# Transformer block: biased attention beside a gated MLP with spline-generated weights

A Trainium2 kernel in Tile, and a series of changes to it. Each change is traced through the code, then its result is given.

For each of four batches the kernel normalizes the input and runs attention in groups of four heads. Meanwhile it expands spline control points into the weight tables `wT` and `dRM`. Attention output plus the residual goes to `mid` in DRAM, for the last batch in the `P` steps of the first plan; the attention pools are closed before the plans, and the MLP runs by the step lists in `plans`, which overlap one batch's gate and up products with the previous batch's down product. In the down product PE accumulates into four banks `sums[b]`, first from `inner` and `lone` and then from the running sums `u`, which VectorE and GpSimd build out of the banks `own[b]`. The framework derives semaphore waits from tile accesses, and a tile takes over a slot only after the earlier owner's accesses have ended.

## The inputs

The reference program's inputs, by name, type and shape:

~~~text
L0_attn_x: float32 [4, 512, 512]
L0_attn_Wq: float32 [512, 512]
L0_attn_bq: float32 [512]
L0_attn_Wk: float32 [512, 512]
L0_attn_bk: float32 [512]
L0_attn_Wv: float32 [512, 512]
L0_attn_bv: float32 [512]
L0_attn_Wo: float32 [512, 512]
L0_attn_bo: float32 [512]
L0_ffn_gate_cp: float32 [8134]
L0_ffn_up_cp: float32 [8134]
L0_ffn_down_cp: float32 [8134]
~~~

## The kernel

This version passes the check below. Parts that the changes do not touch are left out, as marked.

~~~python
import math
from collections import deque
from contextlib import ExitStack
import numpy as np
import concourse.bass as bass
import concourse.tile as tile
from concourse import mybir
from concourse.masks import make_identity
from concourse._compat import with_exitstack
F32 = mybir.dt.float32
I32 = mybir.dt.int32
AF = mybir.ActivationFunctionType
ALU = mybir.AluOpType
PSUM = bass.MemoryType.PSUM
P = 128
B, S, D, H = 4, 512, 512, 16
HD = D // H
INTER = 2048
EPS = 1e-5
NB = D // P
NTT = B * NB
NG = 4
NHG = H // NG
NEG = -3.0e38
LAG = 3
BIG = 3.4e38
SLOPES = [2.0 ** (-8.0 / H * (h + 1)) for h in range(H)]
NSAMP = INTER * D
NCTRL = max(16, int(NSAMP / 128.9))
GRID = np.linspace(0.0, NCTRL - 1.0, NSAMP, dtype=np.float64)
SEG = np.clip(np.floor(GRID).astype(np.int64), 0, NCTRL - 2)
NCG = 8
NCD = 20
NRT = INTER // P
Q32 = 32
ND = 64
NE = 8
NX = 9 + 4
NW, NW4 = 11, 4
NST = NW4 + 1
LINKS = [(0, 0), (2, 1), (1, 0), (2, 2), (1, 1), (3, 2), (4, 3), (3, 3)]
def control_parts(rows, cols, nc):
    seg = SEG.reshape(rows, cols)
    f = GRID.reshape(rows, cols) - seg
# ... lines 45 to 58 left out
    return phi, rel, points
def first_knots(rows, cols):
    start = GRID.reshape(rows, cols)[:, 0]
    return (np.floor(start) + 1.0 - start) / (GRID[1] - GRID[0])
def pieces(rel, knot, rows):
    late = (np.ptp(knot[rows]) > 64.0) & (knot[rows] < 64.0)
    return rel[rows] - late[:, None]
def mixed(piece):
    return np.nonzero(piece.max(axis=0) != piece.min(axis=0))[0]
def cubics(samples):
    s = np.asarray(samples, np.float64)
    half = max(0.5 * np.ptp(s), 1.0)
    v = np.vander((s - s.mean()) / half, min(4, len(s)), increasing=True)
    return np.linalg.qr(v)[0]
def runs(samples):
    s = np.sort(np.asarray(samples, np.int64))
    return np.split(s, np.nonzero(np.diff(s) != 1)[0] + 1) if len(s) else []
def matched(options, room):
    owner = {}
    def place(i, seen):
        for slot in ((r, k) for r in options[i] for k in range(room[r])):
            if slot not in seen:
                seen.add(slot)
                if slot not in owner or place(owner[slot], seen):
                    owner[slot] = i
                    return True
        return False
# ... lines 86 to 91 left out
def down_groups(rel):
    knot = first_knots(D, INTER)
    groups = np.argsort(knot, kind="stable").reshape(NE, D // NE)
    eighth = np.full(INTER, -1)
    for e in range(NE):
        m = mixed(pieces(rel, knot, groups[e]))
        assert (eighth[m] < 0).all()
        eighth[m] = e
    near = [set(eighth[max(s - 1, 0) : s + 2].tolist()) - {-1} for s in range(INTER)]
    near = [[int(e)] if e >= 0 else sorted(n) for e, n in zip(eighth, near)]
    return groups, near
# ... lines 103 to 147 left out
def window(g, w):
    return min(max(8 * g + 129 * w - 1, 0), D - NW)
# ... lines 150 to 180 left out
def down_tables(groups, eighth, alone, order):
# ... lines 182 to 209 left out
    chains.sort(key=np.mean)
    spot, homes, left = {}, [], len(alone)
    for chain in chains:
        first = max(int(chain[0] * Q32 / INTER), max(spot.values(), default=-1) + 1)
        first = min(first, Q32 - left)
        left -= len(chain)
        homes.append((*place[chain[0]], len(chain), first))
        spot.update((i, first + n) for n, i in enumerate(chain))
    parts = np.zeros((D, NCD, NX, Q32))
    for e, g in enumerate(groups):
        r, half = (e, 1) if e < NB else (NE - 1 - e, 0)
        for a in range(NRT // 2):
            mine = order[2 * a + half, r * Q32 : (r + 1) * Q32]
            parts[g, :, a] = phi[g][:, :, mine]
        for s, k in spot.items():
            if eighth[s] != e:
                parts[g, :, NRT // 2, k] = phi[g][:, :, s]
        for j in range(ND // 4):
            at = np.nonzero(period == j)[0]
            for side, there in enumerate(((eighth > e) & (period == j), (eighth < e) & (period == j))):
                there[alone] = False
                if not there.any():
                    continue
                piece = j + 1 - side
                f = grid[g][:, at] - (seg[g] + piece)
                f2, f3 = f * f, f * f * f
                for k, h in enumerate(
                    (
                        0.5 * (-f + 2.0 * f2 - f3),
# ... lines 239 to 242 left out
                ):
                    both = parts[g, piece + k, 9 + 2 * side : 11 + 2 * side]
                    both[:, :, 2 * j : 2 * j + 2] = (h @ cubic[j]).reshape(-1, 2, 2)
                    parts[g, piece + k, 9 + 2 * side : 11 + 2 * side] = both
    rows = np.stack([np.concatenate([groups[NE - 1 - r], groups[r]]) for r in range(NB)])
    table, ranges = [], []
    for c in range(NCD):
        a = parts[rows, c]
        hit = np.nonzero(a.any(axis=(0, 1, 2)))[0]
        lo, hi = int(hit[0]), int(hit[-1]) + 1
# ... lines 253 to 255 left out
def query_scales():
    s = np.zeros((P, NHG), np.float32)
    for h in range(H):
        s[(h % NG) * HD : (h % NG + 1) * HD, h // NG] = 1.0 / math.sqrt(HD) / SLOPES[h]
    return s
def single(a):
    return np.ascontiguousarray(a.astype(np.float32))
# ... lines 263 to 268 left out
HORDER = _rows.reshape(-1)
COEF = single(_coef.transpose(2, 1, 0, 3))
STRETCH, BASIS, DOWN = single(_stretch), single(_basis), single(_down)
QSCALE = query_scales()
def in_order(tc):
    last = {}
    for ins in list(tc.nc.cur_bb.bb.instructions):
        if ins.engine == mybir.EngineType.SP:
            continue
        if ins.engine in last:
            tc.add_manual_dep(
                ins,
                last[ins.engine],
                mybir.DependencyInfo(mybir.DependencyClass.NoSync, mybir.DependencyReason.DATA),
                reason="in order",
            )
        last[ins.engine] = ins.name
@with_exitstack
def block_kernel(
    ctx: ExitStack,
    tc: tile.TileContext,
    xT: bass.AP,
    cols: bass.AP,
    Wo: bass.AP,
    xp: bass.AP,
# ... lines 294 to 303 left out
):
    nc = tc.nc
    xpf = xp.rearrange("b s d -> (b s) d")
    keep = ctx.enter_context(tc.tile_pool(name="keep", bufs=1))
    dram = ctx.enter_context(tc.tile_pool(name="dram", bufs=1, space=bass.MemoryType.DRAM))
    mid = [dram.tile([P, S], F32, name=f"mid{j}") for j in range(NTT)]
    xnT = {}
    samples = [dram.tile([D + Q32, S], F32, name=f"samples{b}") for b in range(B)]
    moments = [dram.tile([NRT * 4 * NST, S], F32, name=f"moments{b}") for b in range(B)]
    feat = {0: keep.tile([P, 2, NB, S], F32, name="feat")}
    wT = keep.tile([P, NB, 4, P], F32, name="wT")
    dRM = keep.tile([P, NRT * P], F32, name="dRM")
    NR = (NRT // 2 + 1) * P
    dR = dRM[:, :NR].rearrange("p (a n) -> p a n", n=P)
    dM = dRM[:, NR : NR + NB * P].rearrange("p (r n) -> p r n", n=P)
    edge = [keep.tile([P, S], F32, name=f"edge{k}") for k in range(2)]
    lone = [keep.tile([P, S], F32, name=f"lone{k}") for k in range(2)]
    basist = keep.tile([P, NRT, ND], F32, name="basist")
    gpt = keep.tile([P, 2, NRT, NCG], F32, name="gpt")
    dpt = keep.tile([P, NB, NCD], F32, name="dpt")
    stretcht = keep.tile([P, len(LINKS), NRT * 4], F32, name="stretcht")
    ident = keep.tile([P, P], F32, name="ident")
    make_identity(nc, ident)
    wp = ctx.enter_context(tc.tile_pool(name="woset", bufs=1))
    xpp = ctx.enter_context(tc.tile_pool(name="xp", bufs=1))
    ctp = ctx.enter_context(tc.tile_pool(name="ctxT", bufs=1))
    xtp = ctx.enter_context(tc.tile_pool(name="xt", bufs=3))
    wsb = {}
    def load_w(name, w, pool):
        wsb[name] = pool.tile([P, NB, D], F32, name=f"w{name}")
        nc.sync.dma_start(out=wsb[name], in_=w.rearrange("(c p) d -> p c d", p=P))
    bcol = wp.tile([P, 5, NHG], F32, name="bcol")
    bocol, qs = bcol[:, 3], bcol[:, 4]
    bqs = wp.tile([P, NHG], F32, name="bqs")
    dist = wp.tile([P, S], F32, name="dist")
    wd = wp.tile([P, NB * S], F32, name="wd")
    wdr = wd[:, : NB * NX * Q32].rearrange("p (r t x) -> p r t x", r=NB, x=Q32)
    ctxT = {}
    def proj(b, r, pool, tag):
        xt = []
        def load():
            xt.append(xtp.tile([P, S], F32, name="xt"))
            nc.sync.dma_start(out=xt[0], in_=xT[b, r * P : (r + 1) * P, :])
        def go():
            ps = pool.tile([P, S], F32, name=tag)
            for c in range(NB):
                nc.tensor.matmul(
                    ps,
                    lhsT=wsb["o"][:, c, r * P : (r + 1) * P],
# ... lines 353 to 356 left out
            nc.vector.scalar_tensor_tensor(
                xt[0], ps, bocol[:, r : r + 1], xt[0], ALU.add, ALU.add
            )
            nc.sync.dma_start(out=mid[b * NB + r], in_=xt[0])
        return [load, go]
    def keep_samples(b):
        nc.sync.dma_start(out=samples[b][:D].rearrange("(c p) s -> p c s", p=P), in_=xnT[b])
    def stretch_moments(b):
        banks = [ps_m.tile([P, S], F32, name="mm") for _ in range(3)]
        place = {0: (0, 0), 2: (0, 1), 1: (1, 0), 3: (1, 1), 4: (2, 0)}
        seen = set()
        for x, (s, q) in enumerate(LINKS):
            k, half = place[s]
            nc.tensor.matmul(
                banks[k][half * 64 : (half + 1) * 64, :],
                lhsT=stretcht[:, x, :],
                rhs=xnT[b][:, q, :],
                start=(s not in seen),
                stop=(s in seen or s in (0, NST - 1)),
            )
            seen.add(s)
        rows = moments[b].rearrange("(m s) d -> s m d", s=NST)
        for k, ps in enumerate(banks):
            n = 64 if k == 2 else P
            o = xtp.tile([P, S], F32, name="out", bufs=2)
            if k == 1:
                nc.scalar.copy(o[:n], ps[:n])
            else:
                nc.vector.tensor_copy(o[:n], ps[:n])
            for s, (at, half) in place.items():
                if at == k:
                    nc.sync.dma_start(out=rows[s], in_=o[half * 64 : (half + 1) * 64])
    def load_feat(b):
        for j in range(NB):
            for w in range(NW4):
                to = feat[b][j * Q32 + w % 2 * NW : j * Q32 + (w % 2 + 1) * NW, w // 2]
                at = [window(NB * q + j, w) for q in range(NB)]
                lo, hi = 0, NB
                if at[1] - at[0] != Q32:
                    lo = 1
                if at[3] - at[2] != Q32:
                    hi = NB - 1
                for q in [*range(lo), *range(hi, NB)]:
                    nc.sync.dma_start(out=to[:, q], in_=samples[b][at[q] : at[q] + NW])
                rows = samples[b][at[lo] : at[lo] + (hi - lo) * Q32]
                nc.sync.dma_start(
                    out=to[:, lo:hi], in_=rows.rearrange("(q r) d -> r q d", r=Q32)[:NW]
                )
            rows = moments[b].rearrange("(q r) d -> r q d", q=NB)
            for part in range(2):
                nc.sync.dma_start(
                    out=feat[b][j * Q32 + 2 * NW : (j + 1) * Q32, part],
                    in_=rows[(2 * j + part) * 2 * NST : (2 * j + part + 1) * 2 * NST],
                )
    with ExitStack() as att:
        spl = att.enter_context(tc.tile_pool(name="spl", bufs=2))
        attw = att.enter_context(tc.tile_pool(name="attw", bufs=1))
        qkp = att.enter_context(tc.tile_pool(name="qk", bufs=2))
        vp = att.enter_context(tc.tile_pool(name="v", bufs=2))
        sp = att.enter_context(tc.tile_pool(name="soft", bufs=1))
        tp = att.enter_context(tc.tile_pool(name="turn", bufs=1))
        stat = att.enter_context(tc.tile_pool(name="stat", bufs=4))
        ps_s = att.enter_context(tc.tile_pool(name="ps_s", bufs=NG, space=PSUM))
        ps_c = att.enter_context(tc.tile_pool(name="ps_c", bufs=1, space=PSUM))
        ps_m = att.enter_context(tc.tile_pool(name="ps_m", bufs=3, space=PSUM))
        xpt = {}
        def load_x(b):
            xpt[b] = xpp.tile([P, NB, D], F32, name="xp")
            for t in range(NB):
                r = (b * NB + t) * P
                nc.sync.dma_start(out=xpt[b][:, t], in_=xpf[r : r + P, :])
        for k in range(2):
            nc.gpsimd.memset(lone[k], 0.0)
            nc.gpsimd.memset(edge[k], 0.0)
        load_x(0)
        load_w("v", Wvp, attw)
        nc.sync.dma_start(out=bcol, in_=cols)
        load_w("q", Wqp, attw)
        load_w("k", Wkp, attw)
        nc.sync.dma_start(out=gpt, in_=rowpts)
        nc.sync.dma_start(out=dpt, in_=downpts)
        nc.sync.dma_start(out=stretcht, in_=stretch)
        nc.sync.dma_start(out=basist, in_=basis)
        nc.gpsimd.iota(
            dist,
            pattern=[[1, S]],
            base=1 - S,
            channel_multiplier=0,
            allow_small_or_imprecise_dtypes=True,
        )
        nc.gpsimd.affine_select(
            out=dist[:, S - P :],
            in_=dist[:, S - P :],
# ... lines 450 to 455 left out
        def row_weight_steps():
            w2 = dRM.rearrange("p (w t x) -> p w t x", w=2, x=2 * Q32)
            size = NRT * 2 * Q32
            spare = [
                feat[0].rearrange("p h c s -> p (h c s)")[:, k * size : (k + 1) * size]
                for k in range(3)
            ]
            temps = [wd[:, :size], wd[:, size : 2 * size]]
            shaped = lambda a: a.rearrange("p (t x) -> p t x", x=2 * Q32)
            tabs = {}
            def load(c):
                def go():
                    tabs[c] = shaped(spare[c % 3])
                    nc.sync.dma_start(out=tabs[c], in_=coef[c])
                return go
            def term(c, w):
                tmp = w2[:, w] if c == 0 else shaped(temps[w])
                def times():
                    g = gpt[:, w, :, c : c + 1].to_broadcast([P, NRT, 2 * Q32])
                    nc.vector.tensor_tensor(tmp, tabs[c], g, ALU.mult)
                def plus():
                    nc.vector.tensor_tensor(w2[:, w], w2[:, w], tmp, ALU.add)
                return [times, plus] if c else [times]
            def turn_rows(q):
                def go():
                    ps = ps_m.tile([P, 4, P], F32, name="mm")
                    for w in range(2):
                        for part in range(2):
                            for k in range(NB):
                                nc.tensor.matmul(
                                    ps[k * Q32 : (k + 1) * Q32, 2 * w + part, :],
                                    lhsT=w2[:, w, NB * q + k, part * Q32 : (part + 1) * Q32],
                                    rhs=ident,
                                    start=True,
                                    stop=True,
                                )
                    nc.scalar.copy(wT[:, q], ps)
                return go
            steps = [(0.0, load(0)), (0.0, load(1))]
            for c in range(NCG):
                if c + 2 < NCG:
                    steps.append((0.0, load(c + 2)))
                for w in range(2):
                    steps += [(1.2, half) for half in term(c, w)]
            return steps, [(1.0, turn_rows(q)) for q in range(NB)]
        offsets = np.cumsum([0] + [NX * (hi - lo) for lo, hi in DOWN_RANGES])
        PER = 2
        widest = int(max(offsets[c + PER] - offsets[c] for c in range(0, NCD, PER)))
        def down_steps():
            tabs = {}
            def clear():
                nc.gpsimd.memset(wd, 0.0)
            def load(r, c):
                def go():
                    lo, hi = int(offsets[c]), int(offsets[c + PER])
                    tabs[r, c] = spl.tile([P, widest], F32, name="tab")
                    nc.sync.dma_start(out=tabs[r, c][:, : hi - lo], in_=downtab[r, :, lo:hi])
                return go
            def term(r, c):
                def go():
# ... lines 516 to 519 left out
                    nc.vector.scalar_tensor_tensor(
# ... lines 521 to 524 left out
                        ALU.mult,
                        ALU.add,
                    )
                return go
            def turn_values(pairs):
                def go():
                    ps = ps_m.tile([P, NB, P], F32, name="mm")
                    for k, a in enumerate(pairs):
                        for r in range(NB):
                            nc.tensor.matmul(
                                ps[r * Q32 : (r + 1) * Q32, k, :],
                                lhsT=wdr[:, r, a],
                                rhs=ident,
                                start=True,
                                stop=True,
                            )
                    nc.scalar.copy(dR[:, pairs[0] : pairs[-1] + 1], ps[:, : len(pairs)])
                return go
            def turn_moments():
                ps = ps_m.tile([P, NB, P], F32, name="mm")
                for r in range(NB):
                    m = wdr[:, r, NRT // 2 + 1 :].rearrange("p t x -> p (t x)")
                    nc.tensor.matmul(ps[:, r, :], lhsT=m, rhs=ident, start=True, stop=True)
                nc.scalar.copy(dM, ps)
# ... lines 549 to 556 left out
        mean = wp.tile([P, NTT, 2], F32, name="mean")
        rstd = wp.tile([P, NTT], F32, name="rstd")
        variance, ready = {}, {}
        def stat_steps(b):
            r = rstd[:, b * NB : (b + 1) * NB]
            def moments_of(t):
                st = stat.tile([P, 6], F32, name="st")
                nc.vector.bn_stats(st, xpt[b][:, t])
                nc.vector.bn_aggr(mean[:, b * NB + t], st)
            def guess():
                variance[b] = var = stat.tile([P, NB], F32, name="var")
                nc.vector.tensor_scalar_add(var, mean[:, b * NB : (b + 1) * NB, 1], EPS)
                nc.vector.tensor_scalar(
                    r.bitcast(I32), var.bitcast(I32), -0.5, float(0x5F3759DF), ALU.mult, ALU.add
                )
            def better():
                nw = stat.tile([P, NB], F32, name="nw")
                nc.vector.tensor_tensor(nw, r, r, ALU.mult)
                nc.vector.tensor_tensor(nw, nw, variance[b], ALU.mult)
                nc.vector.tensor_scalar(nw, nw, -0.5, 1.5, ALU.mult, ALU.add)
                nc.vector.tensor_tensor(r, r, nw, ALU.mult)
            return [lambda t=t: moments_of(t) for t in range(NB)] + [guess] + 4 * [better]
        def first_stats(t0):
            r = rstd[:, t0 : t0 + 2]
            def moments_of(t):
                st = stat.tile([P, 6], F32, name="st")
                nc.vector.bn_stats(st, xpt[0][:, t])
                nc.vector.bn_aggr(mean[:, t], st)
            def root():
                variance[t0] = var = stat.tile([P, NB], F32, name="var")[:, :2]
                nc.vector.tensor_scalar_add(var, mean[:, t0 : t0 + 2, 1], EPS)
                nc.scalar.activation(r, var, AF.Sqrt)
            def better():
                inv = stat.tile([P, NB], F32, name="inv")[:, :2]
                nc.vector.reciprocal(inv, r)
                nw = stat.tile([P, NB], F32, name="nw")[:, :2]
                nc.vector.tensor_tensor(nw, inv, inv, ALU.mult)
                nc.vector.tensor_tensor(nw, nw, variance[t0], ALU.mult)
                nc.vector.tensor_scalar(nw, nw, -0.5, 1.5, ALU.mult, ALU.add)
                nc.vector.tensor_tensor(r, inv, nw, ALU.mult)
            return lambda: moments_of(t0), lambda: moments_of(t0 + 1), root, better
        def norm(b, t):
            def go():
                j = b * NB + t
                xn = tp.tile([P, D], F32, name="xn", bufs=2)
                ready[b, t] = xn
                nc.vector.tensor_scalar(
                    xn,
                    xpt[b][:, t],
                    mean[:, j, 0:1],
                    rstd[:, j : j + 1],
                    ALU.subtract,
                    ALU.mult,
                )
            def turn_it():
                xn = ready.pop((b, t))
                if t == 0:
                    xnT[b] = xtp.tile([P, NB, S], F32, name="xnT", bufs=2)
                ps = ps_m.tile([P, NB, P], F32, name="mm")
                for cb in range(NB):
                    nc.tensor.transpose(ps[:, cb, :], xn[:, cb * P : (cb + 1) * P], ident)
                nc.scalar.copy(xnT[b][:, :, t * P : (t + 1) * P], ps)
            return go, turn_it
        qk, vals = {}, {}
        def project(name, b, hg):
            def go():
                ps = ps_m.tile([P, S], F32, name="mm")
# ... lines 624 to 631 left out
                o = qkp.tile([P, S], F32, name=f"{name}T")
# ... lines 633 to 639 left out
        def value(b, t):
            def go():
                if t == 0:
                    vals[b] = vp.tile([P, NB, D], F32, name="v")
                ps = ps_m.tile([P, D], F32, name="mm")
# ... lines 645 to 656 left out
        def scores(u):
            b, hg, i = u
            nk = (i + 1) * P
            if i != 1:
                banks[b, hg] = [ps_s.tile([P, S], F32, name="s") for _ in range(NG)]
# ... lines 662 to 673 left out
            p = sp.tile([P, NG, nk], F32, name=f"p{i}")
            low = stat.tile([P, NG], F32, name="low")
            total = stat.tile([P, NG], F32, name="sum")
# ... lines 677 to 688 left out
        def exponentials(u, heads):
            p, low, total = soft[u]
            nk = (u[2] + 1) * P
            for j in heads:
                nc.scalar.activation(
                    p[:, j, :nk],
                    p[:, j, :nk],
                    AF.Exp,
                    bias=low[:, j : j + 1],
                    scale=-1.0,
                    accum_out=total[:, j : j + 1],
                )
        def normalize(u):
            p, _, total = soft[u]
            nk = (u[2] + 1) * P
            inv = stat.tile([P, NG], F32, name="inv")
            nc.vector.reciprocal(inv, total)
            for j in range(NG):
                nc.gpsimd.tensor_scalar(
                    p[:, j, :nk], p[:, j, :nk], inv[:, j : j + 1], 1.0, ALU.mult, ALU.mult
                )
        def turn(u, c):
            b, hg, i = u
            if i == c:
                pT[b, hg, c] = tp.tile([P, NG, (NB - c) * P], F32, name=f"pT{c}")
            p = soft[u][0]
            ps = ps_m.tile([P, NG, P], F32, name="mm")
# ... lines 716 to 722 left out
        def values(b, hg):
            ps = ps_c.tile([P, S], F32, name="c")
            for c in range(NB):
                w = pT.pop((b, hg, c))
                for j in range(NG):
                    nc.tensor.matmul(
                        ps[j * HD : (j + 1) * HD, c * P :],
                        lhsT=vals[b][:, c, hg * P + j * HD : hg * P + (j + 1) * HD],
                        rhs=w[:, j, :],
                        start=(c == 0),
                        stop=(c == NB - 1),
                    )
            if hg == 0:
                if b == B - 1:
                    ctxT[b] = wd.rearrange("p (c s) -> p c s", c=NB)
                else:
                    ctxT[b] = ctp.tile([P, NB, S], F32, name="ctxT")
            def keep_it():
                nc.scalar.activation(
                    ctxT[b][:, hg], ps, AF.Identity, bias=bcol[:, 2, hg : hg + 1]
                )
            return keep_it
# ... lines 745 to 747 left out
        def project_out(b, spots):
            for r, n in enumerate(spots):
                load, go = proj(b, r, ps_m, "mm")
                items[n - 2].append(load)
                (early if n % NB == NB - 1 else items)[n].append(go)
        for b in range(B):
            at = 4 * NHG * b
# ... lines 755 to 759 left out
            if b == 0:
                items[0].pop()
                items[0], items[1] = items[1], []
                for n, t in ((1, 1), (2, 2), (3, 3)):
                    items[n].append(value(0, t))
            elif b < B - 1:
                project_out(b - 1, [at + n for n in (4, 5, 6, 7)])
            else:
                project_out(b - 1, [at + n for n in (4, 6, 13, 14)])
            if b + 1 < B:
# ... lines 770 to 773 left out
                for n, t in ((10, 0), (11, 1), (14, 2), (15, 3)):
                    items[at + n].append(value(b + 1, t))
                for n, step in zip((1, 2, 3, 4, 5, 5, 6, 6, 7), stat_steps(b + 1)):
                    small[at + n].append(step)
                if b + 2 < B:
# ... lines 779 to 784 left out
        (row_terms, row_turns), down = row_weight_steps(), down_steps()
        weights = deque(row_terms + down[:3] + row_turns + down[3:])
        warm = ps_m.tile([P, NB, P], F32, name="mm")
        for k in range(16):
            nc.tensor.matmul(warm[:, k % NB, :], lhsT=ident, rhs=ident, start=True, stop=True)
        one, two = first_stats(0), first_stats(2)
        for step in (*one[:3], two[0], one[3]):
            step()
        norms = [norm(0, t) for t in range(NB)]
# ... lines 794 to 810 left out
        def some_weights(us):
            while weights and us > 0.0:
                cost, step = weights.popleft()
                step()
                us -= cost
        for n in range(len(units) + LAG):
            u = units[n] if n < len(units) else None
            old = units[n - LAG] if n >= LAG else None
            if 0 <= n - 1 < len(units):
                normalize(units[n - 1])
            if u:
                scores(u)
            for step in early[n]:
                step()
            keep_it = None
            if n % NB == NB - 1 and n >= NB + LAG:
                g = n // NB - 1
# ... lines 828 to 830 left out
                exponentials(u, range(NG - 1, NG))
            turns = list(range(old[2] + 1)) if old else []
            for c in turns[:1]:
                turn(old, c)
            if u and not keep_it:
                exponentials(u, range(2))
            for c in turns[1:2]:
                turn(old, c)
            if u and not keep_it:
                exponentials(u, range(2, NG))
            budget = 0.0 if n < NB else (2.4, 2.4, 1.2, 2.4)[n % NB] - 0.6 * len(small[n])
            some_weights(0.5 * budget)
            for step in items[n]:
                step()
            for c in turns[2:]:
                turn(old, c)
            for step in small[n]:
                step()
            some_weights(0.5 * budget)
            if old:
                soft.pop(old)
        assert not weights
        values(B - 1, NHG - 1)()
    featp = ctx.enter_context(tc.tile_pool(name="feat", bufs=1))
    midp = ctx.enter_context(tc.tile_pool(name="midp", bufs=NB))
    actp = ctx.enter_context(tc.tile_pool(name="actp", bufs=NB + 1))
    madep = ctx.enter_context(tc.tile_pool(name="made", bufs=NB))
    intp = ctx.enter_context(tc.tile_pool(name="intp", bufs=6 * NB))
    ps_g = ctx.enter_context(tc.tile_pool(name="ps_g", bufs=NB, space=PSUM))
    ps_o = ctx.enter_context(tc.tile_pool(name="ps_o", bufs=NB, space=PSUM))
    def product(b, q, w, pool, tag):
        ps = [pool.tile([P, S], F32, name=tag) for _ in range(NB)]
        for part in range(2):
            for k in range(NB):
                rows = slice(k * Q32, (k + 1) * Q32)
                nc.tensor.matmul(
                    ps[k],
                    lhsT=wT[rows, q, 2 * w + part, :],
                    rhs=feat[b][rows, part, q, :],
                    start=(part == 0),
                    stop=(part == 1),
                )
        return ps
    around = {}
    acts, inner, made, own, sums, res = {}, {}, {}, {}, {}, {}
    def gate(b, q):
        for k, ps in enumerate(product(b, q, 0, ps_g, "g")):
            acts[k] = actp.tile([P, S], F32, name="act")
            nc.scalar.activation(acts[k], ps, AF.Silu)
    def up(b, q, pool=ps_g, tag="g"):
        for k, ps in enumerate(product(b, q, 1, pool, tag)):
            o = intp.tile([P, S], F32, name="inner")
            nc.vector.tensor_tensor(o, ps, acts.pop(k), ALU.mult)
            g = NB * q + k
            inner[b, g] = o
            made[g] = madep.tile([P, S], F32, name="made")
            nc.gpsimd.tensor_copy(made[g], o)
            if g % 2:
                for to, come in ((inner[b, g - 1], made[g]), (o, made[g - 1])):
                    nc.sync.dma_start(out=odd_rows(to), in_=odd_rows(come))
                for f, p, n, at in ALONE:
                    if f // 2 == g // 2:
                        come = made[f ^ p % 2].rearrange("(p o) s -> o p s", o=2)[p % 2]
                        nc.sync.dma_start(
                            out=lone[b % 2][at : at + n], in_=come[p // 2 : p // 2 + n]
                        )
        if q == NB - 1:
            for r in range(1, NB):
                rows = slice(r * Q32, (r + 1) * Q32)
                nc.sync.dma_start(out=lone[b % 2][rows], in_=lone[b % 2][:Q32])
    def odd_rows(t):
        return t.rearrange("(p o) s -> o p s", o=2)[1]
    def inner_moments(b, tiles):
        for g in tiles[::2]:
            if g == 0:
                own[b] = [ps_o.tile([P, S], F32, name="o") for _ in range(NB)]
            for r in range(NB):
                for half in range(2):
                    rows = slice(r * Q32, (r + 1) * Q32)
                    nc.tensor.matmul(
                        own[b][r][half * ND : (half + 1) * ND, :],
                        lhsT=basist[rows, g + half, :],
                        rhs=inner[b, g + half][rows, :],
                        start=(g == 0),
                        stop=(g == NRT - 2),
                    )
        if tiles[-1] == NRT - 1:
            t, turned = [xtp.tile([P, NB, S], F32, name="xnT", bufs=2) for _ in range(2)]
            total = [xpp.tile([P, NB, D], F32, name="xp"), ctp.tile([P, NB, S], F32, name="ctxT")]
            u = [edge[0], *(total[k // NB][:, k % NB] for k in range(NE - 2)), edge[1]]
            for k, bank in enumerate(own.pop(b)):
                if k == 0:
                    nc.vector.tensor_copy(u[NE - 2][:ND], bank[:ND])
                    nc.vector.tensor_copy(u[1][ND:], bank[ND:])
                else:
                    nc.scalar.copy(t[:, k], bank)
                    nc.sync.dma_start(out=turned[:ND, k], in_=t[ND:, k])
                    nc.sync.dma_start(out=turned[ND:, k], in_=t[:ND, k])
            parts = [t[:, k] for k in range(1, NB)] + [turned[:, k] for k in range(NB - 1, 0, -1)]
            around[b] = u, deque(enumerate(parts, 2))
    def add_moments(b, n):
        u, steps = around[b]
        for k, part in [steps.popleft() for _ in range(min(n, len(steps)))]:
            e = NE - 1 - k
            nc.vector.tensor_tensor(u[e][:ND], u[e + 1][:ND], part[:ND], ALU.add)
            nc.gpsimd.tensor_tensor(u[k][ND:], u[k - 1][ND:], part[ND:], ALU.add)
    def down_values(b, tiles, pool, tag):
        if tiles[0] == 0:
            sums[b] = [pool.tile([P, S], F32, name=tag) for _ in range(NB)]
            for r in range(NB):
                res[b, r] = midp.tile([P, S], F32, name="res")
                nc.sync.dma_start(out=res[b, r], in_=mid[b * NB + r])
        steps = [(g // 2, [inner[b, g], inner[b, g + 1]]) for g in tiles[::2]]
        if tiles[-1] == NRT - 1:
            steps.append((NRT // 2, 2 * [lone[b % 2]]))
        for a, values in steps:
            for r in range(NB):
                rows = slice(r * Q32, (r + 1) * Q32)
                for half, o in enumerate(values):
                    cols = slice(half * ND, (half + 1) * ND)
                    nc.tensor.matmul(
                        sums[b][r][cols, :],
                        lhsT=dR[rows, a, cols],
                        rhs=o[rows, :],
                        start=(a == 0),
                        stop=False,
                    )
    def down_moments(b):
        add_moments(b, NE)
        u = around.pop(b)[0]
        for r in reversed(range(NB)):
            for half, e in ((0, NE - 1 - r), (1, r)):
                cols = slice(half * ND, (half + 1) * ND)
                nc.tensor.matmul(
                    sums[b][r][cols, :], lhsT=dM[:, r, cols], rhs=u[e], start=False, stop=True
                )
        for r in reversed(range(NB)):
            o = res.pop((b, r))
            nc.vector.tensor_tensor(o, sums[b][r], o, ALU.add)
            nc.sync.dma_start(out=out[b, r * P : (r + 1) * P, :], in_=o)
    last = [proj(B - 1, r, ps_o, "o") for r in range(NB)]
    for load, _ in last[:3]:
        load()
    plans = [
        "F G0 P0 U0 P1 G1 P2 U1 P3 G2 V2 G3 V3",
        "F G0 m0:8 U0 m8:16 G1 T R0:6 U1 T R6:12 G2 R12:16 U2 S G3 V3",
        "F G0 m0:8 U0 m8:16 G1 T R0:6 U1 T R6:12 G2 R12:16 U2 S G3 V3",
        "G0 m0:8 U0 m8:16 G1 T R0:6 U1 T R6:12 G2 R12:16 U2 S G3 V3",
        "E0:6 m0:16 T E6:16 S",
    ]
    def carry_out(b, steps):
        for step in steps.split():
            kind, which = step[0], step[1:]
            tiles = range(*map(int, which.split(":"))) if ":" in which else None
            if kind == "G":
                gate(b, int(which))
            elif kind == "U":
                up(b, int(which))
            elif kind == "V":
                up(b, int(which), ps_o, "o")
            elif kind == "P":
                last[int(which)][1]()
                if int(which) == 0:
                    last[3][0]()
            elif kind == "M":
                inner_moments(b, tiles)
            elif kind == "m":
                inner_moments(b - 1, tiles)
            elif kind == "F":
                feat[b + 1] = (keep if b % 2 else featp).tile([P, 2, NB, S], F32, name="feat")
                load_feat(b + 1)
            elif kind == "T":
                add_moments(b - 1, 3)
            elif kind == "R":
                down_values(b - 1, tiles, ps_o, "o")
            elif kind == "E":
                down_values(b - 1, tiles, ps_g, "g")
            else:
                down_moments(b - 1)
    for b, steps in enumerate(plans):
        carry_out(b, steps)
def kernel(**inputs):
    import concourse.bacc as _bacc
# ... lines 1014 to 1021 left out
    biases.append(by_columns(np.asarray(inputs["L0_attn_bo"])[HORDER]))
    given["cols"] = np.ascontiguousarray(np.stack(biases + [QSCALE], axis=1).astype(np.float32))
    for k in "qkv":
        given[f"W{k}p"] = np.asarray(inputs[f"L0_attn_W{k}"])
# ... lines 1026 to 1030 left out
    given["downtab"] = DOWN
    nc = _bacc.Bacc("TRN2", target_bir_lowering=False, num_devices=1)
    arrays, args = {}, []
    for name in (
        "xT cols Wo xp Wqp Wkp Wvp rowpts downpts coef stretch basis downtab"
    ).split():
        a = given[name]
        arrays[f"in_{name}_dram"] = a
        args.append(
            nc.dram_tensor(
                f"in_{name}_dram", a.shape, mybir.dt.from_np(a.dtype), kind="ExternalInput"
            ).ap()
        )
    args.append(nc.dram_tensor("out_dram", (B, D, S), F32, kind="ExternalOutput").ap())
# ... lines 1045 to 1050 left out
~~~

## The check

Each version is built for the chip and then run in the instruction-level simulator with its race detector on. The run must end, and the outputs must be finite and agree with the reference within bounds. A version can fail by a data race (a PSUM bank conflict among them), a semaphore race, a deadlock, NaN or inf, wrong values, a read of memory that it has not written, or a refusal by the build. The simulator fills memory that was never written with NaN and refuses most reads of bytes that still belong to an earlier tile. Tile gives a tile its slot at its first write; tiles of one tag take their slots in the order in which the code first writes them, while other ready work may be reordered; a deadlock over slots is found when the kernel is built.

## Change 1, to the kernel above

~~~diff
--- before.py
+++ after.py
@@ -427,7 +427,6 @@
                 nc.sync.dma_start(out=xpt[b][:, t], in_=xpf[r : r + P, :])
         for k in range(2):
             nc.gpsimd.memset(lone[k], 0.0)
-            nc.gpsimd.memset(edge[k], 0.0)
         load_x(0)
         load_w("v", Wvp, attw)
         nc.sync.dma_start(out=bcol, in_=cols)
@@ -890,16 +889,13 @@
                     nc.sync.dma_start(out=odd_rows(to), in_=odd_rows(come))
                 for f, p, n, at in ALONE:
                     if f // 2 == g // 2:
-                        come = made[f ^ p % 2].rearrange("(p o) s -> o p s", o=2)[p % 2]
-                        nc.sync.dma_start(
-                            out=lone[b % 2][at : at + n], in_=come[p // 2 : p // 2 + n]
-                        )
-        if q == NB - 1:
-            for r in range(1, NB):
-                rows = slice(r * Q32, (r + 1) * Q32)
-                nc.sync.dma_start(out=lone[b % 2][rows], in_=lone[b % 2][:Q32])
+                        keep_alone(b, inner[b, f], p, n, at)
     def odd_rows(t):
         return t.rearrange("(p o) s -> o p s", o=2)[1]
+    def keep_alone(b, t, p, n, at):
+        rows = t.rearrange("(p o) s -> o p s", o=2)[p % 2, p // 2 : p // 2 + n]
+        for r in range(NB):
+            nc.sync.dma_start(out=lone[b % 2][r * Q32 + at : r * Q32 + at + n], in_=rows)
     def inner_moments(b, tiles):
         for g in tiles[::2]:
             if g == 0:
@@ -958,13 +954,13 @@
     def down_moments(b):
         add_moments(b, NE)
         u = around.pop(b)[0]
-        for r in reversed(range(NB)):
+        for r in range(NB):
             for half, e in ((0, NE - 1 - r), (1, r)):
                 cols = slice(half * ND, (half + 1) * ND)
                 nc.tensor.matmul(
                     sums[b][r][cols, :], lhsT=dM[:, r, cols], rhs=u[e], start=False, stop=True
                 )
-        for r in reversed(range(NB)):
+        for r in range(NB):
             o = res.pop((b, r))
             nc.vector.tensor_tensor(o, sums[b][r], o, ALU.add)
             nc.sync.dma_start(out=out[b, r * P : (r + 1) * P, :], in_=o)
@@ -976,7 +972,7 @@
         "F G0 m0:8 U0 m8:16 G1 T R0:6 U1 T R6:12 G2 R12:16 U2 S G3 V3",
         "F G0 m0:8 U0 m8:16 G1 T R0:6 U1 T R6:12 G2 R12:16 U2 S G3 V3",
         "G0 m0:8 U0 m8:16 G1 T R0:6 U1 T R6:12 G2 R12:16 U2 S G3 V3",
-        "E0:6 m0:16 T E6:16 S",
+        "E0:12 m0:16 T E12:16 S",
     ]
     def carry_out(b, steps):
         for step in steps.split():
~~~

The change drops the memset of `edge`, fills `lone` in all four quarters from `inner` through `keep_alone`, walks `down_moments` in ascending `r`, and lengthens the first `E` step of the last plan. Two things are to be checked: whether every row of `edge[0]` and `edge[1]` that `down_moments` reads has been written, and whether `inner[b, f]` holds the rows formerly taken from `made` when `keep_alone` copies them.

`u` has `NE` = 8 entries of 128 rows, with `edge[0]` as `u[0]` and `edge[1]` as `u[7]`. `inner_moments` writes `u[6][:ND]` and `u[1][ND:]`. `add_moments` runs k = 2 to 7 and writes `u[e][:ND]` for e = 5 down to 0, and `u[k][ND:]`. These functions therefore give `edge[0]` only rows 0-63 and `edge[1]` only rows 64-127; the removed memset covered the other halves.

`down_moments` reads `rhs=u[e]` over all 128 rows against `lhsT=dM[:, r, cols]`. At r = 0, half 0 takes e = 7, so its first matmul reads rows 0-63 of `edge[1]`, which were never written. The next matmul takes e = 0 and has the same hole in rows 64-127 of `edge[0]`; it is issued second.

`inner[b, f]` keeps its own even rows and receives the odd rows of `made[f ^ 1]` from the two swap DMAs issued just before `keep_alone`. Those are the rows of `made[f ^ p % 2]`, and a copy of odd rows depends on the swaps. The second place holds; the unwritten half of `edge[1]` fails the version.

Verdict: it reads memory that it has not written, or goes out of bounds.

Result: the version read memory that it had not written, or went out of bounds.

~~~text
RuntimeError: Attempt to read data for sbuf tensor edge1_88 (id: 10) accessed memory that's partially uninitialized
~~~

## Change 2, to the kernel above

~~~diff
--- before.py
+++ after.py
@@ -427,7 +427,6 @@
                 nc.sync.dma_start(out=xpt[b][:, t], in_=xpf[r : r + P, :])
         for k in range(2):
             nc.gpsimd.memset(lone[k], 0.0)
-            nc.gpsimd.memset(edge[k], 0.0)
         load_x(0)
         load_w("v", Wvp, attw)
         nc.sync.dma_start(out=bcol, in_=cols)
@@ -871,8 +870,8 @@
                     stop=(part == 1),
                 )
         return ps
-    around = {}
-    acts, inner, made, own, sums, res = {}, {}, {}, {}, {}, {}
+    sums_of = {}
+    acts, inner, made, own, sums, res, dz = {}, {}, {}, {}, {}, {}, {}
     def gate(b, q):
         for k, ps in enumerate(product(b, q, 0, ps_g, "g")):
             acts[k] = actp.tile([P, S], F32, name="act")
@@ -890,16 +889,13 @@
                     nc.sync.dma_start(out=odd_rows(to), in_=odd_rows(come))
                 for f, p, n, at in ALONE:
                     if f // 2 == g // 2:
-                        come = made[f ^ p % 2].rearrange("(p o) s -> o p s", o=2)[p % 2]
-                        nc.sync.dma_start(
-                            out=lone[b % 2][at : at + n], in_=come[p // 2 : p // 2 + n]
-                        )
-        if q == NB - 1:
-            for r in range(1, NB):
-                rows = slice(r * Q32, (r + 1) * Q32)
-                nc.sync.dma_start(out=lone[b % 2][rows], in_=lone[b % 2][:Q32])
+                        keep_alone(b, inner[b, f], p, n, at)
     def odd_rows(t):
         return t.rearrange("(p o) s -> o p s", o=2)[1]
+    def keep_alone(b, t, p, n, at):
+        rows = t.rearrange("(p o) s -> o p s", o=2)[p % 2, p // 2 : p // 2 + n]
+        for r in range(NB):
+            nc.sync.dma_start(out=lone[b % 2][r * Q32 + at : r * Q32 + at + n], in_=rows)
     def inner_moments(b, tiles):
         for g in tiles[::2]:
             if g == 0:
@@ -917,23 +913,19 @@
         if tiles[-1] == NRT - 1:
             t, turned = [xtp.tile([P, NB, S], F32, name="xnT", bufs=2) for _ in range(2)]
             total = [xpp.tile([P, NB, D], F32, name="xp"), ctp.tile([P, NB, S], F32, name="ctxT")]
-            u = [edge[0], *(total[k // NB][:, k % NB] for k in range(NE - 2)), edge[1]]
             for k, bank in enumerate(own.pop(b)):
-                if k == 0:
-                    nc.vector.tensor_copy(u[NE - 2][:ND], bank[:ND])
-                    nc.vector.tensor_copy(u[1][ND:], bank[ND:])
-                else:
-                    nc.scalar.copy(t[:, k], bank)
+                nc.scalar.copy(t[:, k], bank)
+                if k:
                     nc.sync.dma_start(out=turned[:ND, k], in_=t[ND:, k])
                     nc.sync.dma_start(out=turned[ND:, k], in_=t[:ND, k])
+            dz[b] = {1: t[:, 0]}
             parts = [t[:, k] for k in range(1, NB)] + [turned[:, k] for k in range(NB - 1, 0, -1)]
-            around[b] = u, deque(enumerate(parts, 2))
+            to = [total[k // NB][:, k % NB] for k in range(NE - 2)]
+            sums_of[b] = zip(range(2, NE), parts, to)
     def add_moments(b, n):
-        u, steps = around[b]
-        for k, part in [steps.popleft() for _ in range(min(n, len(steps)))]:
-            e = NE - 1 - k
-            nc.vector.tensor_tensor(u[e][:ND], u[e + 1][:ND], part[:ND], ALU.add)
-            nc.gpsimd.tensor_tensor(u[k][ND:], u[k - 1][ND:], part[ND:], ALU.add)
+        for k, part, to in [next(sums_of[b]) for _ in range(n)]:
+            nc.gpsimd.tensor_tensor(to, dz[b][k - 1], part, ALU.add)
+            dz[b][k] = to
     def down_values(b, tiles, pool, tag):
         if tiles[0] == 0:
             sums[b] = [pool.tile([P, S], F32, name=tag) for _ in range(NB)]
@@ -956,15 +948,30 @@
                         stop=False,
                     )
     def down_moments(b):
-        add_moments(b, NE)
-        u = around.pop(b)[0]
-        for r in reversed(range(NB)):
-            for half, e in ((0, NE - 1 - r), (1, r)):
+        add_moments(b, 3)
+        for k in range(NB):
+            behind, before = NB - 1 - k, (1 - k) % NB
+            for half, e in ((0, NE - 1 - behind), (1, behind)):
                 cols = slice(half * ND, (half + 1) * ND)
-                nc.tensor.matmul(
-                    sums[b][r][cols, :], lhsT=dM[:, r, cols], rhs=u[e], start=False, stop=True
-                )
-        for r in reversed(range(NB)):
+                if e < NE - 1:
+                    nc.tensor.matmul(
+                        sums[b][behind][cols, :],
+                        lhsT=dM[:ND, behind, cols],
+                        rhs=dz[b][NE - 1 - e][:ND],
+                        start=False,
+                        stop=(k > (1 - behind) % NB or e == 0),
+                    )
+            for half, e in ((0, NE - 1 - before), (1, before)):
+                cols = slice(half * ND, (half + 1) * ND)
+                if e > 0:
+                    nc.tensor.matmul(
+                        sums[b][before][cols, :],
+                        lhsT=dM[ND:, before, cols],
+                        rhs=dz[b][e][ND:],
+                        start=False,
+                        stop=(k > NB - 1 - before or e == NE - 1),
+                    )
+        for r in range(NB):
             o = res.pop((b, r))
             nc.vector.tensor_tensor(o, sums[b][r], o, ALU.add)
             nc.sync.dma_start(out=out[b, r * P : (r + 1) * P, :], in_=o)
@@ -973,10 +980,10 @@
         load()
     plans = [
         "F G0 P0 U0 P1 G1 P2 U1 P3 G2 V2 G3 V3",
-        "F G0 m0:8 U0 m8:16 G1 T R0:6 U1 T R6:12 G2 R12:16 U2 S G3 V3",
-        "F G0 m0:8 U0 m8:16 G1 T R0:6 U1 T R6:12 G2 R12:16 U2 S G3 V3",
-        "G0 m0:8 U0 m8:16 G1 T R0:6 U1 T R6:12 G2 R12:16 U2 S G3 V3",
-        "E0:6 m0:16 T E6:16 S",
+        "F G0 m0:8 U0 m8:16 G1 T R0:6 U1 R6:12 G2 R12:16 U2 S G3 V3",
+        "F G0 m0:8 U0 m8:16 G1 T R0:6 U1 R6:12 G2 R12:16 U2 S G3 V3",
+        "G0 m0:8 U0 m8:16 G1 T R0:6 U1 R6:12 G2 R12:16 U2 S G3 V3",
+        "E0:12 m0:16 T E12:16 S",
     ]
     def carry_out(b, steps):
         for step in steps.split():
~~~

The change replaces the `edge`-based sums with full-height `dz` sums, splits each `down_moments` product into 64-row matmuls, fills `lone` through `keep_alone`, and rearranges the plans. Two things are to be checked: whether matmuls from rows `:ND` and `ND:` that accumulate into one `sums[b][r]` bank are kept from overlapping, and whether the two `add_moments` calls write every `dz[b]` entry before it is read.

At k = 0, `before` is 1 and half 0 has e = 6: that matmul takes `dM[ND:, before, cols]` and `dz[b][6][ND:]`, so its stationary operand starts at partition 64, and it writes partitions 0-63 of `sums[b][1]`. At k = 2, `behind` is 1 and half 0 again has e = 6: this one takes `dM[:ND, behind, cols]` and `dz[b][1][:ND]`, a row tile at partition 0, and writes the same partitions.

That operand and those of the four matmuls in between (`dz[b]` entries 1, 2, 5 and 7) come from `nc.scalar.copy` and `nc.gpsimd.tensor_tensor`, which do not follow the first matmul. No wait covers its completion. The Trainium skill's PSUM page says that different row tiles may not write one bank and quadrant together, and that software must synchronize them. Issue order on PE is all that relates the two, so they race on `sums[b][1]`.

`sums_of[b]` yields six triples, k = 2 to 7. `T` takes three and `down_moments` takes three before its matmuls, so every `dz[b]` entry is written first; the second place holds.

Verdict: it fails with a data race.

Result: the version failed with a data race.

~~~text
PsumBankConflict: PSUM bank conflict (core 0): PE WRITE(o_4749) and the earlier PE WRITE(o_4749) both use PSUM bank 7, partitions 0-31, and nothing orders them: the earlier instruction is PE instruction #1875 and engine PE is only synchronized with PE instructions through #1872. PSUM collision: two Tensor Engine matmuls from different row tiles (stationary operands at SBUF partitions 64 and 0, tiling mode 64x64) write the same PSUM bank quadrant (partitions 0-63 and 0-63) without ordering. The PE array runs different row tiles of one tiling mode concurrently; on trn2 this is NRT error 1004 (PSUM_COLLISION) at 4 or more fp32 columns per matmul and silently wrong sums at 1-2 columns. Order the two with a semaphore wait, or put them on different banks. (neuron-cc's scheduler fences such pairs, in a pass concourse does not run; Tile serializes the accesses to each PSUM bank.)
[cut]
~~~

## Change 3, to the kernel above

~~~diff
--- before.py
+++ after.py
@@ -890,16 +890,13 @@
                     nc.sync.dma_start(out=odd_rows(to), in_=odd_rows(come))
                 for f, p, n, at in ALONE:
                     if f // 2 == g // 2:
-                        come = made[f ^ p % 2].rearrange("(p o) s -> o p s", o=2)[p % 2]
-                        nc.sync.dma_start(
-                            out=lone[b % 2][at : at + n], in_=come[p // 2 : p // 2 + n]
-                        )
-        if q == NB - 1:
-            for r in range(1, NB):
-                rows = slice(r * Q32, (r + 1) * Q32)
-                nc.sync.dma_start(out=lone[b % 2][rows], in_=lone[b % 2][:Q32])
+                        keep_alone(b, inner[b, f], p, n, at)
     def odd_rows(t):
         return t.rearrange("(p o) s -> o p s", o=2)[1]
+    def keep_alone(b, t, p, n, at):
+        rows = t.rearrange("(p o) s -> o p s", o=2)[p % 2, p // 2 : p // 2 + n]
+        for r in range(NB):
+            nc.sync.dma_start(out=lone[b % 2][r * Q32 + at : r * Q32 + at + n], in_=rows)
     def inner_moments(b, tiles):
         for g in tiles[::2]:
             if g == 0:
@@ -958,13 +955,13 @@
     def down_moments(b):
         add_moments(b, NE)
         u = around.pop(b)[0]
-        for r in reversed(range(NB)):
+        for r in range(NB):
             for half, e in ((0, NE - 1 - r), (1, r)):
                 cols = slice(half * ND, (half + 1) * ND)
                 nc.tensor.matmul(
                     sums[b][r][cols, :], lhsT=dM[:, r, cols], rhs=u[e], start=False, stop=True
                 )
-        for r in reversed(range(NB)):
+        for r in range(NB):
             o = res.pop((b, r))
             nc.vector.tensor_tensor(o, sums[b][r], o, ALU.add)
             nc.sync.dma_start(out=out[b, r * P : (r + 1) * P, :], in_=o)
@@ -976,7 +973,7 @@
         "F G0 m0:8 U0 m8:16 G1 T R0:6 U1 T R6:12 G2 R12:16 U2 S G3 V3",
         "F G0 m0:8 U0 m8:16 G1 T R0:6 U1 T R6:12 G2 R12:16 U2 S G3 V3",
         "G0 m0:8 U0 m8:16 G1 T R0:6 U1 T R6:12 G2 R12:16 U2 S G3 V3",
-        "E0:6 m0:16 T E6:16 S",
+        "E0:12 m0:16 T E12:16 S",
     ]
     def carry_out(b, steps):
         for step in steps.split():
~~~

The change fills each quarter of `lone` directly from `inner` through `keep_alone`, walks `down_moments` in ascending `r`, and moves six more tiles into the first `E` step of the last plan. Two things are to be checked: whether `inner[b, f]` holds the rows formerly taken from `made` when `keep_alone` copies them, and whether the longer `E` step leaves the open groups of `sums` and `own` in separate banks.

In `up`, at odd g, two DMAs replace the odd rows of `inner[b, g - 1]` and `o` with those of `made[g]` and `made[g - 1]`. So `inner[b, f]` holds even rows of `made[f]` and odd rows of `made[f ^ 1]`, exactly what `made[f ^ p % 2]` supplied. `keep_alone` comes after the swaps, and where it reads odd rows, which they write, it waits for them. It writes rows `r * Q32 + at` onward for r = 0 to 3; rows that `ALONE` does not name keep the zeros of `nc.gpsimd.memset(lone[k], 0.0)`, which covered all quarters.

In the last plan `E` draws `sums[3]` from `ps_g`, four banks released by the Silu reads of `G3`. `m0:16` draws `own[3]` from `ps_o`, the other four, released by the `V3` multiplications. `E0:12` runs a = 0 to 5, needing tiles 0 to 11 from `U0` to `U2`; `E12:16` runs a = 6 to 8. In `sums`, `start` is set only at a = 0, and no bank is shared with `own`.

In the ascending loop each r still closes its own bank, after all additions and with both `edge` tiles zeroed at the start.

Verdict: it passes the check.

Result: the version passed the check.

## Change 4, on top of change 3

~~~diff
--- before.py
+++ after.py
@@ -970,9 +970,9 @@
         load()
     plans = [
         "F G0 P0 U0 P1 G1 P2 U1 P3 G2 V2 G3 V3",
-        "F G0 m0:8 U0 m8:16 G1 T R0:6 U1 T R6:12 G2 R12:16 U2 S G3 V3",
-        "F G0 m0:8 U0 m8:16 G1 T R0:6 U1 T R6:12 G2 R12:16 U2 S G3 V3",
-        "G0 m0:8 U0 m8:16 G1 T R0:6 U1 T R6:12 G2 R12:16 U2 S G3 V3",
+        "F G0 m0:8 U0 m8:16 G1 T R0:6 U1 R6:12 G2 R12:16 U2 S G3 V3",
+        "F G0 m0:8 U0 m8:16 G1 T R0:6 U1 R6:12 G2 R12:16 U2 S G3 V3",
+        "G0 m0:8 U0 m8:16 G1 T R0:6 U1 R6:12 G2 R12:16 U2 S G3 V3",
         "E0:12 m0:16 T E12:16 S",
     ]
     def carry_out(b, steps):
~~~

The change removes the second `T` step from the three middle plans, so `down_moments` performs the remaining additions itself. Two things are to be checked: whether `add_moments(b, NE)` completes every entry of `u` before the matmuls read it, and whether the held `xnT`, `xp` and `ctxT` tiles still let every later tile obtain its slot without a deadlock.

`around[b]` holds six steps, k = 2 to 7. The remaining `T` pops three, k = 2 to 4. In `down_moments`, `add_moments(b, NE)` pops `min(8, 3)` = 3, k = 5 to 7, ahead of the matmul loop. By then rows `:ND` are filled in `u[0]` to `u[5]` by the additions and in `u[6]` by the bank copy; rows `ND:` are filled in `u[2]` to `u[7]` and `u[1]` likewise. The memset supplies the two outer halves. The matmuls read these tiles, so each waits for its additions.

`t` and `turned` fill the two `xnT` slots, and `total` fills the single `xp` and `ctxT` slots. Between `T` and `S` the steps `R`, `U` and `G` create only `res`, `o`, `g`, `act`, `inner` and `made` tiles. The next claim on the held slots is the next plan's last `m` step, after every read of them has been issued, the last in `S`. The delayed additions need only `turned`, whose writes are issued before `T`, and entries of `u` that earlier additions write. No later tile blocks them, so no circle of waits forms.

Verdict: it passes the check.

Result: the version passed the check.
